# Batch 0 normalisation chain on the Pool engine, with an extra scaled pass over the `us` sums buffer

A Trainium2 kernel in raw Bass, reviewed for correctness before it was run.

## The reference

~~~python
import numpy as np
import jax
import jax.numpy as jnp
def _softmax(x, axis=-1):
    return jax.nn.softmax(x, axis=axis)
def _gelu(x):
    return jax.nn.gelu(x, approximate=True)
def _silu(x):
    return jax.nn.silu(x)
def _sigmoid(x):
    return jax.nn.sigmoid(x)
def _layernorm(x, axis=-1, eps=1e-05):
    m = jnp.mean(x, axis=axis, keepdims=True)
    v = jnp.var(x, axis=axis, keepdims=True)
    return (x - m) / jnp.sqrt(v + eps)
def _scatter_add(tgt, idx, src, axis=0):
    return tgt.at[idx].add(src)
def _segment_sum(src, seg, n):
    return jax.ops.segment_sum(src, seg, n)
kernel_name = 'mk_conv_attn_hybrid_d2_conv_nhwc128_r2_56ab4b'
def setup_inputs(seed: int=0):
    np.random.seed(seed)
    _w = jnp.asarray
    def _rec_inputs():
        import jax
        import jax.numpy as jnp
        _gk = jax.random.key(seed)
        x = -0.000929 + 1 * jax.random.normal(jax.random.fold_in(_gk, 1), (2, 32, 32, 64), jnp.float32)
        return x
    x = _rec_inputs()
    def _L0_conv_setup():
        import jax, jax.numpy as jnp
        import numpy as np
        B, H, W, C = (2, 32, 32, 64)
        NH, K = (4, 7)
        HD = C // NH
        SCALE = HD ** (-0.5)
        def _window_starts(L):
            i = jnp.arange(L)
            return jnp.clip(i - K // 2, 0, L - K)
        key = jax.random.key(seed)
        ks = jax.random.split(key, 5)
        return {'x': jax.random.normal(ks[0], (B, H, W, C), jnp.float32), 'w_qkv': jax.random.normal(ks[1], (C, 3 * C), jnp.float32) * 0.02, 'b_qkv': jnp.zeros((3 * C,), jnp.float32), 'rpb': jax.random.normal(ks[2], (NH, 2 * K - 1, 2 * K - 1), jnp.float32) * 0.02, 'w_proj': jax.random.normal(ks[3], (C, C), jnp.float32) * 0.02, 'b_proj': jnp.zeros((C,), jnp.float32)}
    _L0_conv_all = _L0_conv_setup()
    _L0_conv_in = {k: v for k, v in _L0_conv_all.items() if k in ('w_qkv', 'b_qkv', 'rpb', 'w_proj', 'b_proj')}
    del _L0_conv_all
    def _L1_attn_setup():
        import jax, jax.numpy as jnp
        import numpy as np
        SCALE = 0.1
        TEMP = 0.5
        EPS = 1e-06
        key = jax.random.key(seed)
        k1, = jax.random.split(key, 1)
        x = jax.random.normal(k1, (4, 2048, 64), dtype=jnp.float32)
        ln_weight = jnp.ones((64,), dtype=jnp.float32)
        ln_bias = jnp.zeros((64,), dtype=jnp.float32)
        return {'x': x, 'ln_weight': ln_weight, 'ln_bias': ln_bias}
    _L1_attn_all = _L1_attn_setup()
    _L1_attn_in = {k: v for k, v in _L1_attn_all.items() if k in ('ln_weight', 'ln_bias')}
    del _L1_attn_all
    def _L1_ffn_setup():
        import jax, jax.numpy as jnp
        import numpy as np
        NB, NOPS = (33, 19)
        D, H = (64, 256)
        B, S = (8, 512)
        CARRY_OPS = [0, 1, 2, 10, 11, 12, 13]
        def _build_masks():
            am = np.zeros((NB, NOPS), dtype=bool)
            fm = np.zeros((NB, NOPS), dtype=bool)
            fm[0, :] = True
            for b in range(1, 8):
                am[b, CARRY_OPS] = True
                fm[b, CARRY_OPS] = True
            am[8, [14, 15, 8, 9]] = True
            fm[8, [14, 15, 8, 9]] = True
            for b in range(16, 32):
                fm[b, [3, 4]] = True
            am[32, [10, 11, 12, 13]] = True
            fm[32, [5, 6, 7, 2, 4, 10, 11, 12, 13]] = True
            return (jnp.asarray(am), jnp.asarray(fm))
        key = jax.random.key(seed)
        ks = jax.random.split(key, 9)
        sd = 1.0 / np.sqrt(D)
        sh = 1.0 / np.sqrt(H)
        am, fm = _build_masks()
        return {'x': jax.random.normal(ks[0], (B, S, D), jnp.float32), 'ffn_w1': jax.random.normal(ks[1], (NB, NOPS, D, H), jnp.float32) * sd, 'ffn_b1': jnp.zeros((NB, NOPS, H), jnp.float32), 'ffn_w2': jax.random.normal(ks[2], (NB, NOPS, H, D), jnp.float32) * sh, 'ffn_b2': jnp.zeros((NB, NOPS, D), jnp.float32), 'wq': jax.random.normal(ks[3], (NB, NOPS, D, D), jnp.float32) * sd, 'wk': jax.random.normal(ks[4], (NB, NOPS, D, D), jnp.float32) * sd, 'wv': jax.random.normal(ks[5], (NB, NOPS, D, D), jnp.float32) * sd, 'wo': jax.random.normal(ks[6], (NB, NOPS, D, D), jnp.float32) * sd, 'attn_mask': am, 'ffn_mask': fm}
    _L1_ffn_all = _L1_ffn_setup()
    _L1_ffn_in = {k: v for k, v in _L1_ffn_all.items() if k in ('ffn_w1', 'ffn_b1', 'ffn_w2', 'ffn_b2', 'wq', 'wk', 'wv', 'wo', 'attn_mask', 'ffn_mask')}
    del _L1_ffn_all
    return {'x': x, 'L0_conv_w_qkv': _L0_conv_in['w_qkv'], 'L0_conv_b_qkv': _L0_conv_in['b_qkv'], 'L0_conv_rpb': _L0_conv_in['rpb'], 'L0_conv_w_proj': _L0_conv_in['w_proj'], 'L0_conv_b_proj': _L0_conv_in['b_proj'], 'L1_attn_ln_weight': _L1_attn_in['ln_weight'], 'L1_attn_ln_bias': _L1_attn_in['ln_bias'], 'L1_ffn_ffn_w1': _L1_ffn_in['ffn_w1'], 'L1_ffn_ffn_b1': _L1_ffn_in['ffn_b1'], 'L1_ffn_ffn_w2': _L1_ffn_in['ffn_w2'], 'L1_ffn_ffn_b2': _L1_ffn_in['ffn_b2'], 'L1_ffn_wq': _L1_ffn_in['wq'], 'L1_ffn_wk': _L1_ffn_in['wk'], 'L1_ffn_wv': _L1_ffn_in['wv'], 'L1_ffn_wo': _L1_ffn_in['wo'], 'L1_ffn_attn_mask': _L1_ffn_in['attn_mask'], 'L1_ffn_ffn_mask': _L1_ffn_in['ffn_mask']}
def reference(x, L0_conv_w_qkv, L0_conv_b_qkv, L0_conv_rpb, L0_conv_w_proj, L0_conv_b_proj, L1_attn_ln_weight, L1_attn_ln_bias, L1_ffn_ffn_w1, L1_ffn_ffn_b1, L1_ffn_ffn_w2, L1_ffn_ffn_b2, L1_ffn_wq, L1_ffn_wk, L1_ffn_wv, L1_ffn_wo, L1_ffn_attn_mask, L1_ffn_ffn_mask):
    import jax
    import jax.numpy as jnp
    def _L0_conv_ref(x, w_qkv, b_qkv, rpb, w_proj, b_proj):
        import jax, jax.numpy as jnp
        import numpy as np
        B, H, W, C = (2, 32, 32, 64)
        NH, K = (4, 7)
        HD = C // NH
        SCALE = HD ** (-0.5)
        def _window_starts(L):
            i = jnp.arange(L)
            return jnp.clip(i - K // 2, 0, L - K)
        qkv = (x @ w_qkv + b_qkv).reshape(B, H, W, 3, NH, HD)
        q = qkv[..., 0, :, :] * SCALE
        k = qkv[..., 1, :, :]
        v = qkv[..., 2, :, :]
        a = jnp.arange(K)
        idx_h = _window_starts(H)[:, None] + a[None, :]
        idx_w = _window_starts(W)[:, None] + a[None, :]
        k_nb = k[:, idx_h][:, :, :, idx_w]
        v_nb = v[:, idx_h][:, :, :, idx_w]
        attn = jnp.einsum('bhwnd,bhpwqnd->bnhwpq', q, k_nb)
        bidx_h = idx_h - jnp.arange(H)[:, None] + (K - 1)
        bidx_w = idx_w - jnp.arange(W)[:, None] + (K - 1)
        bias = rpb[:, bidx_h[:, :, None, None], bidx_w[None, None]]
        attn = attn + bias.transpose(0, 1, 3, 2, 4)[None]
        attn = jax.nn.softmax(attn.reshape(B, NH, H, W, K * K), axis=-1)
        attn = attn.reshape(B, NH, H, W, K, K)
        out = jnp.einsum('bnhwpq,bhpwqnd->bhwnd', attn, v_nb).reshape(B, H, W, C)
        return out @ w_proj + b_proj
    def _L1_attn_ref(x, ln_weight, ln_bias):
        import jax, jax.numpy as jnp
        import numpy as np
        SCALE = 0.1
        TEMP = 0.5
        EPS = 1e-06
        xn = x / jnp.maximum(jnp.linalg.norm(x, axis=-1, keepdims=True), 1e-12)
        sim = jnp.einsum('bnd,bmd->bnm', xn, xn) / TEMP
        sim = jax.nn.softmax(sim, axis=-1)
        sim = sim + jax.nn.softmax(sim, axis=-2)
        x_neg = jnp.einsum('bnm,bmd->bnd', sim, x)
        y = x - SCALE * x_neg
        mu = jnp.mean(y, axis=-1, keepdims=True)
        var = jnp.mean((y - mu) ** 2, axis=-1, keepdims=True)
        out = (y - mu) / jnp.sqrt(var + EPS) * ln_weight + ln_bias
        return out
    def _L1_ffn_ref(x, ffn_w1, ffn_b1, ffn_w2, ffn_b2, wq, wk, wv, wo, attn_mask, ffn_mask):
        import jax, jax.numpy as jnp
        import numpy as np
        NB, NOPS = (33, 19)
        D, H = (64, 256)
        B, S = (8, 512)
        CARRY_OPS = [0, 1, 2, 10, 11, 12, 13]
        def _build_masks():
            am = np.zeros((NB, NOPS), dtype=bool)
            fm = np.zeros((NB, NOPS), dtype=bool)
            fm[0, :] = True
            for b in range(1, 8):
                am[b, CARRY_OPS] = True
                fm[b, CARRY_OPS] = True
            am[8, [14, 15, 8, 9]] = True
            fm[8, [14, 15, 8, 9]] = True
            for b in range(16, 32):
                fm[b, [3, 4]] = True
            am[32, [10, 11, 12, 13]] = True
            fm[32, [5, 6, 7, 2, 4, 10, 11, 12, 13]] = True
            return (jnp.asarray(am), jnp.asarray(fm))
        scale = jnp.asarray(1.0 / np.sqrt(D), x.dtype)
        def step(h, p):
            op = jnp.argmax(h[0, 0, :NOPS])
            q = h @ p['wq'][op]
            k = h @ p['wk'][op]
            v = h @ p['wv'][op]
            attn = jax.nn.softmax(jnp.einsum('bqd,bkd->bqk', q, k) * scale, axis=-1)
            y = jnp.einsum('bqk,bkd->bqd', attn, v) @ p['wo'][op]
            h = jnp.where(p['am'][op], y, h)
            z = jax.nn.relu(h @ p['w1'][op] + p['b1'][op]) @ p['w2'][op] + p['b2'][op]
            h = jnp.where(p['fm'][op], z, h)
            return (h, None)
        xs = {'w1': ffn_w1, 'b1': ffn_b1, 'w2': ffn_w2, 'b2': ffn_b2, 'wq': wq, 'wk': wk, 'wv': wv, 'wo': wo, 'am': attn_mask, 'fm': ffn_mask}
        out, _ = jax.lax.scan(step, x, xs)
        return out
    def _gn(v, G=32, eps=1e-05):
        B_, H_, W_, C_ = v.shape
        g = v.reshape(B_, H_, W_, G, C_ // G)
        m = jnp.mean(g, axis=(1, 2, 4), keepdims=True)
        s = jnp.var(g, axis=(1, 2, 4), keepdims=True)
        return ((g - m) / jnp.sqrt(s + eps)).reshape(v.shape)
    def _ln_c(v, eps=1e-06):
        m = jnp.mean(v, axis=-1, keepdims=True)
        s = jnp.var(v, axis=-1, keepdims=True)
        return (v - m) / jnp.sqrt(s + eps)
    def _ln_t(v, eps=1e-05):
        m = jnp.mean(v, axis=-1, keepdims=True)
        s = jnp.var(v, axis=-1, keepdims=True)
        return (v - m) / jnp.sqrt(s + eps)
    def _to_tokens(v):
        B_, H_, W_, C_ = v.shape
        return v.reshape(B_, H_ * W_, C_)
    def _from_tokens(t, like):
        return t.reshape(like.shape)
    x = x + _L0_conv_ref(_gn(x), L0_conv_w_qkv, L0_conv_b_qkv, L0_conv_rpb, L0_conv_w_proj, L0_conv_b_proj)
    t = _to_tokens(x)
    t = t + _L1_attn_ref(_ln_t(t), L1_attn_ln_weight, L1_attn_ln_bias)
    t = t + _L1_ffn_ref(_ln_t(t), L1_ffn_ffn_w1, L1_ffn_ffn_b1, L1_ffn_ffn_w2, L1_ffn_ffn_b2, L1_ffn_wq, L1_ffn_wk, L1_ffn_wv, L1_ffn_wo, L1_ffn_attn_mask, L1_ffn_ffn_mask)
    x = _from_tokens(t, x)
    return x
_drawn_inputs = setup_inputs
def setup_inputs(seed=0):
    import zlib
    import numpy as np
    out = dict(_drawn_inputs(seed))
    spreads = {'L0_conv_b_qkv': (0.0, 0.492),
     'L0_conv_b_proj': (0.0, 0.1),
     'L1_attn_ln_weight': (1.0, 0.2),
     'L1_attn_ln_bias': (0.0, 0.1),
     'L1_ffn_ffn_b1': (0.0, 0.1),
     'L1_ffn_ffn_b2': (0.0, 0.1)}
    factors = {'L0_conv_w_qkv': 8.0, 'L0_conv_rpb': 8.0, 'L0_conv_w_proj': 3.088}
    for name, (base, spread) in spreads.items():
        noise = np.random.default_rng([zlib.crc32(name.encode()), seed]).standard_normal(out[name].shape)
        drawn = base * np.exp(spread * noise) if base else spread * noise
        out[name] = jnp.asarray(drawn.astype(out[name].dtype))
    for name, factor in factors.items():
        out[name] = (out[name] * factor).astype(out[name].dtype)
    return out
~~~

## The kernel before

This version passed the check below.

Parts that the change does not touch are left out, as marked.

~~~python
import concourse.bass as bass
from concourse import mybir
from concourse.alu_op_type import AluOpType as ALU
from contextlib import ExitStack
F32 = mybir.dt.float32
F32R = mybir.dt.float32r
I32 = mybir.dt.int32
U32 = mybir.dt.uint32
U8 = mybir.dt.uint8
ACT = mybir.ActivationFunctionType
AX = mybir.AxisListType
B, IMG, C = 2, 32, 64
N = IMG * IMG
NT = N // 128
NH, KW = 4, 7
HD = C // NH
RW = 2 * KW - 1
WIN = KW * IMG
OUTSIDE = 1.0e30
NB, NOPS = 33, 19
HID = 256
DEAD = 1000.0
OF_OP = 4096
WORD = 1 << 18
FIRST, REST = {}, {}
# ... lines 26 to 33 left out
REC = {"w1": (0, HID), "w2": (HID, HID + 2 * C), "b1": (HID + 2 * C, HID + 2 * C + 2), "b2": (HID + 2 * C + 2, HID + 2 * C + 3)}
NREC = HID + 2 * C + 3
PAD = IMG
def laid_out(i):
# ... lines 38 to 63 left out
    put("qkb", np.tile(i["L0_conv_b_qkv"][:2 * C].reshape(2, C).T, (B, 1)))
# ... lines 65 to 86 left out
ROWS = 8
GROUPS = IMG // ROWS
LANES = ROWS * IMG
def slot(r, kr):
    return kr - r + (KW // 2 if r // ROWS < GROUPS - 1 else KW - 1)
SLOTS = max(slot(r, first_row(r) + KW - 1) for r in range(IMG)) + 1
# ... lines 93 to 97 left out
def build(nc, x_tok, x_chan, first, rest, rec, rpb, masks, keys, wq, wk, wv, wo, out):
    ctx = ExitStack()
    with ctx:
        def sb(name, shape, dt=F32):
            return ctx.enter_context(nc.sbuf_tensor(name, shape, dt))
        def sem(name):
            return ctx.enter_context(nc.semaphore(name))
# ... lines 105 to 141 left out
        sd = sb("sd", [128, 2, NT * B])
        rstd = sb("rstd", [128, NT * B])
        rs = sb("rs", [128, 4, NT * B])
        xh = sb("xh", [128, B, N], F32R)
# ... lines 146 to 178 left out
        ff = spare[:, 4 * N:8 * N].rearrange("p (i n) -> p i n", i=4)
        us = spare[:, 8 * N:10 * N].rearrange("p (b n) -> p b n", b=B)
        tokens = dict(t=NT, b=B, c=C)
        a = gnT[:, :].rearrange("p (t b c) -> p t b c", **tokens)
# ... lines 183 to 190 left out
        H = att[:, :]
# ... lines 192 to 196 left out
        PS = ctx.enter_context(nc.psum_tensor("PS", [128, 8 * 512], F32))
# ... lines 198 to 205 left out
        pe_s, pe_v, pe_rb, pe_pv, pe_pr = sem("pe_s"), sem("pe_v"), sem("pe_rb"), sem("pe_pv"), sem("pe_pr")
        pe_nT, pe_sim, pe_rB, pe_u, pe_y = sem("pe_nT"), sem("pe_sim"), sem("pe_rB"), sem("pe_u"), sem("pe_y")
        pe_hT, pe_row, pe_h, pe_oT = sem("pe_hT"), sem("pe_row"), sem("pe_h"), sem("pe_oT")
        pe_zb = [sem("pe_zb0"), sem("pe_zb1")]
        pe_aqkv, pe_asc, pe_atr, pe_ao, pe_ay = sem("pe_aqkv"), sem("pe_asc"), sem("pe_atr"), sem("pe_ao"), sem("pe_ay")
        chain, dve_zero, dve_rs = sem("chain"), sem("dve_zero"), sem("dve_rs")
        dve_brow, dve_avg, dve_var, dve_gn, dve_qb = (sem("dve_brow"), sem("dve_avg"), sem("dve_var"),
                                                              sem("dve_gn"), sem("dve_qb"))
        dve_q, dve_s, dve_t, dve_ri, dve_att, dve_t1 = (sem("dve_q"), sem("dve_s"), sem("dve_t"),
                                                               sem("dve_ri"), sem("dve_att"), sem("dve_t1"))
        dve_ve0, dve_ve1, dve_xn, dve_xa, dve_rinv, dve_r, dve_xc, dve_y, dve_h0 = (
            sem("dve_ve0"), sem("dve_ve1"), sem("dve_xn"), sem("dve_xa"), sem("dve_rinv"), sem("dve_r"), sem("dve_xc"),
            sem("dve_y"), sem("dve_h0"))
        h_half = [sem("h_half0"), sem("h_half1")]
        decided, rest_live = sem("decided"), sem("rest_live")
        dve_z, dve_o = sem("dve_z"), sem("dve_o")
        dve_aqkv, dve_aqs, dve_amx, dve_apn, dve_apt, dve_ao = (sem("dve_aqkv"), sem("dve_aqs"), sem("dve_amx"),
                                                                sem("dve_apn"), sem("dve_apt"), sem("dve_ao"))
        act_sd, act_q, act_k, act_p, act_rb = sem("act_sd"), sem("act_q"), sem("act_k"), sem("act_p"), sem("act_rb")
        act_sqrt, act_xh, act_xa, act_e, act_f, act_us = (sem("act_sqrt"), sem("act_xh"), sem("act_xa"), sem("act_e"),
                                                          sem("act_f"), sem("act_us"))
        act_z, act_ap, act_root = sem("act_z"), sem("act_ap"), sem("act_root")
        pe_z0, act_z0 = sem("pe_z0"), sem("act_z0")
        act_v, dve_d = sem("act_v"), sem("dve_d")
        pool_xb, pool_d, pool_xn, pool_a = sem("pool_xb"), sem("pool_d"), sem("pool_xn"), sem("pool_a")
        pool_t1b, pool_t2, pool_h0, pool_links = sem("pool_t1b"), sem("pool_t2"), sem("pool_h0"), sem("pool_links")
        aw_v = [w.rearrange("s o c d -> (s o) c d") for w in (wq, wk, wv, wo)]
        NQ = 2
        HALF = N // NQ
        def pending(eng, reg):
            return eng.snap(eng.snap(reg, min_val=0, max_val=WORD - 1) % OF_OP, min_val=0, max_val=OF_OP - 1)
        def hold(eng, s, value):
            eng.wait_ge(s, value)
            eng.sem_inc(held, 1)
        block = ctx.enter_context(nc.Block())
        @block.sync
        def _(sp):
            for j in range(NQ):
                sp.dma_start(xchan[:, HALF * j:HALF * j + HALF], x_chan[:, HALF * j:HALF * j + HALF]).then_inc(d_x[j], 16)
            sp.dma_start(sfirst[:, :], first).then_inc(d_first, 16)
            sp.dma_start(m8[:, :, :], masks).then_inc(d_mask, 16)
            sp.dma_start(base[:, :, :], keys).then_inc(d_mask, 16)
            for h in range(NH):
                src = bass.AP(rpb.tensor, rpb.offset + h * (RW * RW + 2 * PAD) + PAD + (KW - 1) - (IMG - 1),
                              [[1, IMG], [RW, RW], [1, IMG]])
                sp.dma_start(rawbias[IMG * h:IMG * h + IMG, :, :], src).then_inc(d_rpb, 16)
            sp.dma_start(srest[:, :], rest).then_inc(d_rest, 16)
            sp.dma_start(xtok[:, :, :, :], x_tok).then_inc(d_xtok, 16)
            n = sp.alloc_register("sp_n")
            nf = sp.alloc_register("sp_nf")
            na = sp.alloc_register("sp_na")
            for r in (n, nf, na):
                sp.reg_mov(r, 0)
            key = sp.alloc_register("sp_key")
            sp.wait_ge(decided, 1)
            sp.reg_load(key, ctl[0:1, 0:1])
            with sp.While(lambda: sp.snap(key) < WORD):
                k = pending(sp, key)
                op = sp.snap(sp.snap(key) // OF_OP, min_val=0, max_val=NOPS - 1)
                row = sp.snap((k // 4) * NOPS + op, min_val=0, max_val=NB * NOPS - 1)
                with sp.If((k // 2) % 2 == 1):
                    done = sp.snap(nf)
                    sp.wait_ge(pe_zb[1], done * 4 + 1)
                    sp.dma_start(w1[:, :], rec[bass.ds(row, 1), :, 0:HID].rearrange("u p w -> (u p) w")).then_inc(d_w1, 16)
                    sp.wait_ge(rest_live, done + 1)
                    sp.dma_start(stage[:, :], rec[bass.ds(row, 1), :, HID:NREC].rearrange("u p w -> (u p) w")).then_inc(d_wr, 16)
                    sp.reg_add(nf, nf, 1)
                with sp.If(k % 2 == 1):
                    sp.wait_ge(pe_ay, sp.snap(na) * NQ + 1)
                    for i in range(4):
                        for b in range(B):
                            sp.dma_start(aw[C * b:C * b + C, i, b, :],
                                         aw_v[i][bass.ds(row, 1), :, :].rearrange("u c d -> (u c) d")).then_inc(d_aw, 16)
                    sp.reg_add(na, na, 1)
                sp.reg_add(n, n, 1)
                hold(sp, decided, sp.snap(n) + 1)
                sp.reg_load(key, ctl[0:1, 0:1])
            for j in range(NQ):
                sp.wait_ge(dve_o, j + 1)
                sp.dma_start(out[:, 4 * j:4 * j + 4, :, :], cen[:, 4 * j:4 * j + 4, :, :]).then_inc(d_out, 16)
            sp.wait_ge(d_out, 16 * NQ)
        @block.gpsimd
        def _(pool):
            made = [0]
            def then(ins):
                made[0] += 1
                ins.then_inc(pool_links, 1)
                pool.wait_ge(pool_links, made[0])
            nc.gpsimd.memset(qbd[C:2 * C, :, 0, :, :], 0.0).then_inc(zeroed, 1)
            pool.wait_ge(zeroed, 1)
            nc.gpsimd.memset(vbd[:, :, :, :], 0.0).then_inc(zeroed, 1)
            pool.wait_ge(zeroed, 2)
            nc.gpsimd.memset(aw[:, :, :, :], 0.0)
            nc.gpsimd.memset(minus_half[:, :], -0.5)
            pool.drain()
            pool.sem_inc(zeroed, 1)
            pool.wait_ge(zeroed, 3)
            nc.gpsimd.memset(qbd[0:C, IMG // 2:, 1, :, :], 0.0).then_inc(zeroed, 1)
            pool.wait_ge(d_xtok, 16)
            pool.wait_ge(dve_brow, 1)
            nc.gpsimd.tensor_tensor(xtok[:, :, :, :].rearrange("p t b c -> p (t b) c"),
                                    xtok[:, :, :, :].rearrange("p t b c -> p (t b) c"),
                                    brow[:, :].unsqueeze(1).broadcast_to([128, NT * B, C]), ALU.add).then_inc(pool_xb, 1)
            def diagonals(g):
                pool.wait_ge(dve_ri, g + 1)
                if g >= 2:
                    pool.wait_ge(pe_rb, g - 1)
                for b in range(B):
                    ins = nc.gpsimd.tensor_tensor(
                        dinv[:, g % 2, b, :, :],
                        kc("eye32").unsqueeze(1).broadcast_to([128, ROWS, IMG]),
                        prinv[:, ROWS * g:ROWS * g + ROWS, b].unsqueeze(2).broadcast_to([128, ROWS, IMG]), ALU.mult)
                ins.then_inc(pool_d, 1)
            def norm1(g):
                cols = slice(4 * g, 4 * g + 4)
                last = g == GROUPS - 1
                pool.wait_ge(dve_rs, g + 1)
                if not last:
                    then(nc.gpsimd.tensor_tensor(rs[:, 2:4, cols], rs[:, 0:2, cols],
                                                 minus_half[:, 0:1].unsqueeze(2).broadcast_to([128, 2, 4]), ALU.pow))
                else:
                    pool.wait_ge(dve_xn, 1)
                wide = [128, 4, C]
                flat = "p t b c -> p (t b) c"
                then(nc.gpsimd.tensor_tensor(cen[:, 2 * g:2 * g + 2, :, :].rearrange(flat), t1[:, 2 * g:2 * g + 2, :, :].rearrange(flat),
                                             mv[:, cols, 0].unsqueeze(2).broadcast_to(wide), ALU.subtract))
                if not last:
                    twice = [128, 4, 2, C]
                    nc.gpsimd.tensor_tensor(xn2[:, 2 * g:2 * g + 2, :, :].rearrange("p t b (k c) -> p (t b) k c", k=2),
                                            cen[:, 2 * g:2 * g + 2, :, :].rearrange(flat).unsqueeze(2).broadcast_to(twice),
                                            rs[:, 3, cols].unsqueeze(2).unsqueeze(3).broadcast_to(twice), ALU.mult).then_inc(pool_xn, 1)
                nc.gpsimd.tensor_tensor(a[:, 2 * g:2 * g + 2, :, :].rearrange(flat), cen[:, 2 * g:2 * g + 2, :, :].rearrange(flat),
                                        rs[:, 2, cols].unsqueeze(2).broadcast_to(wide), ALU.mult).then_inc(pool_a, 1)
            diagonals(0)
            diagonals(1)
            norm1(0)
            diagonals(2)
            norm1(1)
            norm1(2)
            norm1(3)
            pool.wait_ge(pool_a, GROUPS)
            nc.gpsimd.tensor_tensor(t1b[:, :, :, :].rearrange("p t b c -> p (t b) c"), t1[:, :, :, :].rearrange("p t b c -> p (t b) c"),
                                    kc("lnb").unsqueeze(1).broadcast_to([128, NT * B, C]), ALU.add).then_inc(pool_t1b, 1)
            wide = [128, NT // 2, C]
            def half(j):
                return slice(4 * j, 4 * j + 4), slice(4 * B * j, 4 * B * j + 4 * B, B)
            def inverse_root(n, cols):
                pool.wait_ge(dve_ve0, n)
                then(nc.gpsimd.tensor_tensor(rstd[:, cols], sd[:, 0, cols], minus_half[:, 0:1].broadcast_to([128, NT // 2]), ALU.pow))
            for j in range(NQ):
                t, cols = half(j)
                inverse_root(2 * j + 1, cols)
                of = y[:, t, 0, :]
                then(nc.gpsimd.tensor_tensor(of, of, mv[:, cols, 0].unsqueeze(2).broadcast_to(wide), ALU.subtract))
                then(nc.gpsimd.tensor_tensor(of, of, rstd[:, cols].unsqueeze(2).broadcast_to(wide), ALU.mult))
                then(nc.gpsimd.tensor_tensor(of, of, kc("lnw").unsqueeze(1).broadcast_to(wide), ALU.mult))
                nc.gpsimd.tensor_tensor(t2[:, t, 0, :], of, t1b[:, t, 0, :], ALU.add).then_inc(pool_t2, 1)
                inverse_root(2 * j + 2, cols)
                pool.wait_ge(pool_t2, j + 1)
                then(nc.gpsimd.tensor_tensor(of, t2[:, t, 0, :], mv[:, cols, 0].unsqueeze(2).broadcast_to(wide), ALU.subtract))
                nc.gpsimd.tensor_tensor(xn[:, t, 0, :], of, rstd[:, cols].unsqueeze(2).broadcast_to(wide), ALU.mult).then_inc(pool_h0, 1)
        @block.tensor
        def _(pe):
            pe.sem_inc(pe_ay, 1)
            pe.sem_inc(pe_zb[1], 1)
            def keep_clock(n, to=bank(5), of=srest[:, 0:512]):
                for _ in range(n):
                    nc.tensor.matmul(to[:, 0:of.shape[1]], of[:, 0:128], of, start=True, stop=True)
            pe.wait_ge(d_first, 16)
            pe.wait_ge(dve_avg, 1)
            nc.tensor.matmul(bank(2)[:, 0:1], kc("pairavg"), gmv[:, 0:1], start=True, stop=True).then_inc(pe_avg, 1)
            keep_clock(1, bank(0), sfirst[:, 0:256])
            pe.wait_ge(dve_avg, 2)
            nc.tensor.matmul(bank(2)[:, 1:2], kc("pairavg"), gtmp[:, 1:2], start=True, stop=True).then_inc(pe_avg, 1)
            keep_clock(1, bank(0), sfirst[:, 0:256])
            for j in range(NQ):
                pe.wait_ge(dve_gn, j + 1)
                cols = gnT[:, HALF * j:HALF * j + HALF]
                nc.tensor.matmul(bank(4 + j), wqkv[:, 0, :], cols,
                                 start=True, stop=True).then_inc(pe_q, 1)
                nc.tensor.matmul(bank(6 + j), wqkv[:, 1, :], cols,
                                 start=True, stop=True).then_inc(pe_k, 1)
            def values(r):
                for h in range(NH):
                    ins = nc.tensor.matmul(bank(0, 2)[IMG * h:IMG * h + IMG, IMG * r:IMG * r + IMG],
                                           gnT[:, IMG * r:IMG * r + IMG],
                                           wqkv[:, 2, :].rearrange("p (b c) -> p b c", b=B)[:, :, HD * h:HD * h + HD],
                                           start=True, stop=True)
                if r % 16 == 15:
                    ins.then_inc(pe_v, 1)
            RING = (2, 3, 7)
            def scores(r):
                if r >= len(RING):
                    pe.wait_ge(dve_s, B * (r - len(RING) + 1))
                elif r == 2:
                    pe.wait_ge(act_k, 2)
                for b in range(B):
                    ins = nc.tensor.matmul(bank(RING[r % 3])[:, 256 * b:256 * b + WIN],
                                           qbd[:, r, b, :, :].rearrange("p h w -> p (h w)"),
                                           kT[:, IMG * first_row(r):IMG * first_row(r) + WIN],
                                           start=True, stop=True)
                ins.then_inc(pe_s, 1)
            def norms(g):
                last = g == GROUPS - 1
                if last:
                    pe.wait_ge(dve_d, 1)
                else:
                    pe.wait_ge(pool_d, g + 1)
                    if g >= 1:
                        pe.wait_ge(dve_t1, g)
                        pe.wait_ge(act_rb, g)
                for b in range(B):
                    ins = nc.tensor.matmul(bank(7 if last else 6)[C * b:C * b + C, 0:LANES], kc("vmask")[:, 0:C],
                                           dinv[:, g % 2, b, :, :].rearrange("p r w -> p (r w)"), start=True, stop=True)
                ins.then_inc(pe_rb, 1)
            def weighted(g, part=range(ROWS)):
                pieces = list(key_rows(g, part))
                flat = probT[:, g % 2, :, :, :].rearrange("p r b w -> p (r b w)")
                for n, (kr, q, nq) in enumerate(pieces):
                    q0 = q - ROWS * g
                    for b in range(B):
                        base = (q0 * B + b) * SLOTS * IMG + slot(q, kr) * IMG
                        rhs = bass.AP(flat.tensor, flat.offset + base, [flat.ap[0], [(B * SLOTS - 1) * IMG, nq], [1, IMG]])
                        ins = nc.tensor.matmul(bank(4 + g % 2)[C * b:C * b + C, IMG * q0:IMG * (q0 + nq)],
                                               vbd[:, kr, b, :], rhs, start=n == 0 and part.start == 0,
                                               stop=n == len(pieces) - 1 and part.stop == ROWS,
                                               skip_group_check=True)
                    if n == len(pieces) - 1 and part.stop == ROWS:
                        ins.then_inc(pe_pv, 1)
                    yield
            def project(g):
                pe.wait_ge(dve_att, g + 1)
                if g < GROUPS - 1:
                    pe.wait_ge(act_rb, g + 1)
                else:
                    pe.wait_ge(dve_t1, g)
                for t in (2 * g, 2 * g + 1):
                    ins = nc.tensor.matmul(bank(6)[:, LANES + 128 * (t % 2):LANES + 128 * (t % 2) + 128],
                                           att[:, 128 * t:128 * t + 128], wpr, start=True, stop=True)
                ins.then_inc(pe_pr, 1)
            def normal_tokens(j):
                if j == 0:
                    pe.wait_ge(pool_xn, 2)
                else:
                    pe.wait_ge(pool_xn, 3)
                    pe.wait_ge(dve_xn, 1)
                for b in range(B):
                    for t in range(4 * j, 4 * j + 4):
                        to = bank(b) if j == 0 else bank(7 - b)
                        ins = nc.tensor.transpose(to[:, 128 * (t % 4):128 * (t % 4) + 128], xn2[:, t, b, :], ident)
                    ins.then_inc(pe_nT, 1)
            pe.wait_ge(d_rest, 16)
            nc.tensor.matmul(bank(1)[:, 0:C], kc("vb", C).broadcast_to([C, 128]), wpr[0:C, 0:C],
                             start=True, stop=True).then_inc(pe_vb, 1)
            pe.wait_ge(zeroed, 2)
            pe.wait_ge(dve_zero, 1)
            pe.wait_ge(dve_gn, NQ)
            work = iter(())
            for r in range(IMG):
                if r % (IMG // 2) == 0:
                    pe.wait_ge(act_q, r // (IMG // 2) + 1)
                    pe.wait_ge(dve_q, r // (IMG // 2) + 1)
                    if r:
                        pe.wait_ge(zeroed, 4)
                    if r == 0:
                        pe.wait_ge(act_k, 1)
                if first_row(r) + KW > IMG // 2 and (r == 0 or first_row(r - 1) + KW <= IMG // 2):
                    pe.wait_ge(act_k, 2)
                scores(r)
                if r == 1:
                    for rv in range(IMG // 2):
                        values(rv)
                g, rg = r // ROWS, r % ROWS
                if r == 4:
                    pe.wait_ge(dve_brow, 1)
                if r in range(4, 12):
                    for rv in (2 * r + 8, 2 * r + 9):
                        values(rv)
                if rg == 3 and g >= 1:
                    for _ in work:
                        pass
                    pe.wait_ge(dve_t, 4 * g)
                    pe.wait_ge(act_v, min(g, 2))
                    if g == 1:
                        pe.wait_ge(act_q, 2)
                        pe.wait_ge(dve_q, 2)
                        pe.wait_ge(act_k, 2)
                    work = weighted(g - 1)
                for _ in range(3 if g == GROUPS - 1 else 2):
                    next(work, None)
                if rg == 4 and g >= 2:
                    project(g - 2)
                if rg == 7 and g >= 1:
                    norms(g - 1)
            for _ in work:
                pass
            pe.wait_ge(act_v, 2)
            keep_clock(2, bank(0))
            pe.wait_ge(dve_t, 4 * GROUPS - 1)
            for n, _ in enumerate(weighted(GROUPS - 1, range(ROWS - 2))):
                if n == 5:
                    project(GROUPS - 2)
            pe.wait_ge(dve_t, 4 * GROUPS)
            for _ in weighted(GROUPS - 1, range(ROWS - 2, ROWS)):
                pass
            norms(GROUPS - 1)
            normal_tokens(0)
            project(GROUPS - 1)
            keep_clock(4)
            pe.wait_ge(dve_t1, GROUPS)
            normal_tokens(1)
            keep_clock(2)
            def similarities(b, m):
                i = NT * b + m
                if m == 0:
                    pe.wait_ge(dve_xa, NQ * (b + 1))
                    pe.wait_ge(act_xa, B + b + 1)
                if i >= 2:
                    pe.wait_ge(act_e, i - 1)
                for part, lhs in enumerate((xh, xl)):
                    for j in range(NQ):
# ... lines 527 to 551 left out
            def to_tokens(b, j, to):
                pe.wait_ge(act_us, NQ * b + j + 1)
                for t in range(4 * j, 4 * j + 4):
                    ins = nc.tensor.matmul(to[:, C * t:C * t + C], us[:, b, 128 * t:128 * t + 128], kc("fold"),
                                           start=True, stop=True)
                ins.then_inc(pe_y, 1)
# ... lines 558 to 706 left out
        def _(act):
# ... lines 708 to 792 left out
            def take_sums(b, j):
                act.wait_ge(pe_u, NT if b == 0 else NT + j + 1)
                nc.scalar.activation(us[:, b, HALF * j:HALF * j + HALF], bank(6 - 2 * b + j), ACT.Copy).then_inc(act_us, 1)
            def root(n, j):
                act.wait_ge(dve_ve1, n + 1)
# ... lines 798 to 858 left out
        def _(dve):
# ... lines 860 to 874 left out
            link(v.tensor_tensor(gtmp[:, 0:1], gmv[:, 0:1], bank(2)[:, 0:1], ALU.subtract))
            link(v.tensor_tensor(gtmp[:, 1:2], gtmp[:, 0:1], gtmp[:, 0:1], ALU.mult))
            dve.wait_ge(dve_avg, 1)
            v.tensor_tensor(gtmp[:, 1:2], gtmp[:, 1:2], gmv[:, 1:2], ALU.add).then_inc(dve_avg, 1)
            dve.wait_ge(d_first, 16)
            v.tensor_scalar(qbm[:, :], kc("qmask"), qkb[:, 0:1], None, ALU.mult).then_inc(dve_qb, 1)
            dve.wait_ge(pe_avg, 2)
            v.tensor_scalar(gtmp[:, 2:3], bank(2)[:, 1:2], 1e-5, None, ALU.add).then_inc(dve_var, 1)
            dve.wait_ge(act_sd, 1)
            link(v.reciprocal(gtmp[:, 4:5], gtmp[:, 3:4]))
            for j in range(NQ):
                v.tensor_scalar(gnT[:, HALF * j:HALF * j + HALF], xchan[:, HALF * j:HALF * j + HALF], bank(2)[:, 0:1],
                                gtmp[:, 4:5], ALU.subtract, ALU.mult).then_inc(dve_gn, 1)
            dve.wait_ge(d_rpb, 16 * NH)
            backwards = bass.AP(rawbias.tensor, rawbias.offset + RW * IMG - 1, [rawbias.ap[0], [-IMG, RW], [-1, IMG]])
            dve.wait_ge(d_rest, 16)
            link(v.scalar_tensor_tensor(bias[:, :, :], backwards, -1.0,
                                        kc("outside").unsqueeze(1).broadcast_to([128, RW, IMG]), ALU.mult, ALU.add))
            def queries(j, h):
                rows = slice(IMG // 2 * j, IMG // 2 * (j + 1))
                if h == 0:
                    dve.wait_ge(pe_q, j + 1)
                ins = v.tensor_scalar(qbd[C:2 * C, rows, 1, h, :],
                                      bank(4 + j)[C:2 * C, :].rearrange("p (r w) -> p r w", w=IMG),
                                      qkb[C:2 * C, 0:1], kc("qmask")[C:2 * C, NH + h:NH + h + 1], ALU.add, ALU.mult)
                if h == NH - 1:
                    ins.then_inc(dve_q, 1)
# ... lines 902 to 904 left out
            dve.wait_ge(pe_vb, 1)
            v.tensor_tensor(brow[:, :], kc("pb"), bank(1)[:, 0:C], ALU.add).then_inc(dve_brow, 1)
            def shifted_scores(i):
                r = i // B
# ... lines 909 to 912 left out
                v.tensor_tensor_reduce(out=sneg[:, i % 4, :],
                                       in0=bank((2, 3, 7)[r % 3])[:, 256 * (i % B):256 * (i % B) + WIN],
                                       in1=bias[:, d:d + KW, :].rearrange("p d k -> p (d k)"), scale=1.0, scalar=3.0e38,
                                       op0=ALU.add, op1=ALU.min, accum_out=nmax[:, i:i + 1]).then_inc(dve_s, 1)
            def flip(c):
                g = c // 4
# ... lines 919 to 934 left out
            def normalise(g):
                dve.wait_ge(pe_pv, g + 1)
                dve.wait_ge(act_rb, g + 1)
                v.tensor_tensor(att[:, LANES * g:LANES * g + LANES], bank(4 + g % 2)[:, 0:LANES], rbs[:, g % 2, :],
                                ALU.mult).then_inc(dve_att, 1)
            def residual(g):
                dve.wait_ge(pe_pr, g + 1)
                dve.wait_ge(pool_xb, 1)
                v.tensor_tensor(t1[:, 2 * g:2 * g + 2, :, :].rearrange("p t b c -> p (t b c)"),
                                bank(6)[:, LANES:LANES + 2 * 128],
                                xtok[:, 2 * g:2 * g + 2, :, :].rearrange("p t b c -> p (t b c)"), ALU.add).then_inc(dve_t1, 1)
            def token_stats(src, cols):
                for t, b in cols:
# ... lines 948 to 952 left out
            EPS = 1e-5
            def norm1_stats(g):
                dve.wait_ge(dve_t1, g + 1)
                token_stats(t1, [(t, b) for t in (2 * g, 2 * g + 1) for b in range(B)])
                cols = slice(4 * g, 4 * g + 4)
                v.tensor_scalar(rs[:, 0, cols], mv[:, cols, 1], EPS, None, ALU.add)
                v.tensor_scalar(rs[:, 1, cols], mv[:, cols, 1], float(C), EPS * 1e-24, ALU.mult, ALU.max)
                dve.drain()
                dve.sem_inc(dve_rs, 1)
# ... lines 962 to 967 left out
            def diagonals(g):
                dve.wait_ge(dve_ri, g + 1)
                dve.wait_ge(pe_rb, g - 1)
                for b in range(B):
                    ins = v.tensor_tensor(dinv[:, g % 2, b, :, :], kc("eye32").unsqueeze(1).broadcast_to([128, ROWS, IMG]),
                                          prinv[:, ROWS * g:ROWS * g + ROWS, b].unsqueeze(2).broadcast_to([128, ROWS, IMG]), ALU.mult)
                ins.then_inc(dve_d, 1)
            for i in range(B * IMG):
# ... lines 976 to 999 left out
            for t in (NT - 2, NT - 1):
                for b in range(B):
                    k = B * t + b
                    ins = v.tensor_scalar(xn2[:, t, b, :].rearrange("p (k c) -> p k c", k=2),
                                          t1[:, t, b, :].unsqueeze(1).broadcast_to([128, 2, C]),
                                          mv[:, k, 0:1], rs[:, 3, k:k + 1], ALU.subtract, ALU.mult)
            ins.then_inc(dve_xn, 1)
            for b in range(B):
# ... lines 1008 to 1011 left out
            link(v.tensor_copy(mf[:, :, :], m8[:, :, :]))
            link(v.scalar_tensor_tensor(mf[:, 0, :], mf[:, 1, :], 2.0, mf[:, 0, :], ALU.mult, ALU.add))
            link(v.tensor_scalar(mf[:, 1, :], mf[:, 0, :], 0.0, None, ALU.is_equal))
            link(v.scalar_tensor_tensor(mf[:, 0, :], mf[:, 0, :], 1.0 / WORD, mf[:, 1, :], ALU.mult, ALU.add))
            link(v.tensor_tensor(code[:, :], mf[:, 0, :], base[:, 1, :], ALU.add))
            link(v.tensor_reduce(turn[0:NOPS, 2, 0:1], code[:, :], AX.X, ALU.min))
            link(v.transpose(turn[:, 3, :], turn[:, 2, :]))
# ... lines 1019 to 1022 left out
            def rows(b, m):
                if b == 0 and m >= 4:
                    dve.wait_ge(pe_u, m - 3)
                of = sims[b][:, N * m:N * m + N]
                v.tensor_tensor(rr[:, m % 4, :] if b == 0 else of, of, bank(2 * b, 2), ALU.mult).then_inc(dve_r, 1)
            def columns(b, m):
                i = NT * b + m
                dve.wait_ge(act_f, i + 1)
                link(v.reciprocal(cinv[:, i:i + 1], csum[:, i:i + 1]))
                v.tensor_scalar(xc[:, b, m, :], a[:, m, b, :], cinv[:, i:i + 1], None, ALU.mult).then_inc(dve_xc, 1)
            for j in range(NQ):
                inverse_sums(0, j)
# ... lines 1035 to 1044 left out
            def keep(b, tiles, of):
                n = len(tiles)
                t = slice(tiles[0], tiles[0] + n)
                link(v.scalar_tensor_tensor(y[:, t, b, :], of[:, C * t.start:C * t.stop].rearrange("p (t c) -> p t c", c=C), -0.1,
                                            a[:, t, b, :], ALU.mult, ALU.add))
            def variances(src, b, tiles, eps, signal):
                token_stats(src, [(t, b) for t in tiles])
                cols = slice(B * tiles[0] + b, B * tiles[-1] + b + 1, B)
                v.tensor_scalar(sd[:, 0, cols], mv[:, cols, 1], eps, None, ALU.add).then_inc(signal, 1)
            def half(j):
                return range(4 * j, 4 * j + 4)
# ... lines 1056 to 1070 left out
            def normed(j, of, n):
# ... lines 1072 to 1076 left out
                for t in tiles:
                    ins = v.scalar_tensor_tensor(y[:, t, 1, :], y[:, t, 1, :], mv[:, B * t + 1, 0:1], kc("lnw"), ALU.subtract, ALU.mult)
                dve.wait_ge(act_sqrt, n)
                link(v.reciprocal(rstd[:, cols], sd[:, 1, cols]))
                for t in tiles:
                    ins = v.scalar_tensor_tensor(t2[:, t, 1, :], y[:, t, 1, :], rstd[:, B * t + 1:B * t + 2], t1b[:, t, 1, :],
                                                 ALU.mult, ALU.add)
                link(ins)
                variances(t2, 1, tiles, 1e-5, dve_ve1)
                at = slice(4 * j, 4 * j + 4)
                v.tensor_tensor(y[:, at, 1, :], t2[:, at, 1, :], mv[:, cols, 0].unsqueeze(2).broadcast_to([128, 4, C]), ALU.subtract)
                dve.wait_ge(act_sqrt, n + 1)
                link(v.reciprocal(rstd[:, cols], sd[:, 1, cols]))
                ins = v.tensor_tensor(xn[:, at, 1, :], y[:, at, 1, :], rstd[:, cols].unsqueeze(2).broadcast_to([128, 4, C]), ALU.mult)
                ins.then_inc(dve_h0, 1)
            def decide(row):
# ... lines 1093 to 1098 left out
                dve.drain()
                v.tensor_scalar(ctl[:, :], word[:, :], float(WORD), None, ALU.mult).then_inc(decided, 1)
            def steps_ahead():
                dve.drain()
# ... lines 1103 to 1129 left out
            with dve.While(lambda: dve.snap(key) < WORD):
                k = pending(dve, key)
                with dve.If(k % 2 == 1):
# ... lines 1133 to 1138 left out
                    with dve.Fori(0, NT) as t:
                        tiles = dve.snap(nt)
                        v.tensor_copy(aqs, aq[:, bass.ds(t * 128, 128)]).then_inc(dve_aqs, 1)
                        for b in range(B):
                            hold(dve, pe_asc, tiles * B + b + 1)
                            v.tensor_reduce(am_stat[:, 0:1], bank(0, 2), AX.X, ALU.max, negate=True)
                            dve.drain()
                            v.tensor_scalar(am_stat[:, 1:2], am_stat[:, 0:1], C ** -0.5, None, ALU.mult).then_inc(dve_amx, 1)
                            hold(dve, act_ap, tiles * B + b + 2)
                            v.reciprocal(am_stat[:, 3:4], am_stat[:, 2:3])
                            dve.drain()
                            v.tensor_scalar(ap_, ap_, am_stat[:, 3:4], None, ALU.mult).then_inc(dve_apn, 1)
                            hold(dve, pe_atr, tiles * B + b + 1)
                            v.tensor_copy(apt, bank(2, 2)).then_inc(dve_apt, 1)
# ... lines 1153 to 1164 left out
                with dve.If((k // 2) % 2 == 1):
# ... lines 1166 to 1170 left out
                    for i, (j, mc) in enumerate(((0, 0), (0, 1), (1, 0))):
                        dve.wait_ge(pe_zb[1], done * 4 + i + 2)
                        v.tensor_scalar(z[:, j, 1, mc, :], bank(4 * j + 2 * mc + 1), b1l[:, mc:mc + 1], 0.0,
                                        ALU.add, ALU.max).then_inc(dve_z, 1)
                        if i == 0:
                            hold(dve, pe_row, dve.snap(n) + 1)
                            decide(row0[:, 0:NOPS])
                    dve.wait_ge(pe_h, done * NQ + 1)
                    v.tensor_scalar(H[:, 0:HALF], bank(0), b2l[:, 0:1], None, ALU.add).then_inc(h_half[0], 1)
                    steps_ahead()
                    dve.reg_add(nf, nf, 1)
# ... lines 1182 to 1184 left out
            for j in range(NQ):
                dve.wait_ge(pe_oT, j + 1)
                v.tensor_tensor(cen[:, 4 * j:4 * j + 4, :, :].rearrange("p t b c -> p (t b c)"), bank(2 + j),
                                t2[:, 4 * j:4 * j + 4, :, :].rearrange("p t b c -> p (t b c)"), ALU.add).then_inc(dve_o, 1)
def kernel(**inputs):
    import numpy as _np
# ... lines 1191 to 1195 left out
    for name, v in laid_out({k: _np.asarray(v) for k, v in inputs.items()}).items():
        v = _np.ascontiguousarray(v)
        arrays[f"in_{name}_dram"] = v
        args.append(nc.dram_tensor(f"in_{name}_dram", v.shape, _mybir.dt.from_np(v.dtype), kind="ExternalInput").ap())
    args.append(nc.dram_tensor("out_dram", (128, NT, B, C), F32, kind="ExternalOutput").ap())
# ... lines 1201 to 1204 left out
~~~

## The change

The Pool engine carries batch 0 through the end of the attention block: inverse roots of the variances, the affine layer norm, the residual sum `t2`, and the second normalisation into `xn`, one half of the tokens at a time. The Vector engine does the same for batch 1 in parallel. This version adds one Pool `tensor_scalar` per half. It takes sixteen columns of batch 1's slab of `us`, multiplies them by `rstd[:, 0:1]`, adds 1e-5, and stores them in batch 0's slab, whose sums have already been turned into tokens.

~~~diff
--- before.py
+++ after.py
@@ -362,8 +362,9 @@
                 nc.gpsimd.tensor_tensor(t2[:, t, 0, :], of, t1b[:, t, 0, :], ALU.add).then_inc(pool_t2, 1)
                 inverse_root(2 * j + 2, cols)
                 pool.wait_ge(pool_t2, j + 1)
                 then(nc.gpsimd.tensor_tensor(of, t2[:, t, 0, :], mv[:, cols, 0].unsqueeze(2).broadcast_to(wide), ALU.subtract))
+                nc.gpsimd.tensor_scalar(us[:, 0, 0:16], us[:, 1, 0:16], rstd[:, 0:1], 1e-5, ALU.mult, ALU.add)
                 nc.gpsimd.tensor_tensor(xn[:, t, 0, :], of, rstd[:, cols].unsqueeze(2).broadcast_to(wide), ALU.mult).then_inc(pool_h0, 1)
         @block.tensor
         def _(pe):
             pe.sem_inc(pe_ay, 1)
~~~

## The check

The check is the build for the chip, then a run in the instruction-level simulator with its race detector on. The run must end, and the outputs must be finite and agree with the reference within bounds. The ways it can end:

A. it passes
B. a data race: two accesses to the same memory (SBUF, PSUM or DRAM) that nothing orders, a PSUM bank conflict among them
C. a semaphore race: a wait that different increments can meet, or an increment or clear that is not ordered with a wait and can change what the wait sees
D. deadlock or hang: instructions wait on each other for ever, whether the build finds the cycle, the simulator stops, or the run times out
E. NaN or inf turns up in an output or on the way
F. wrong values: finite, but they differ from the reference by more than the check allows
G. a read of memory that was never written or still holds another tile's data, or an access out of bounds
H. the build refuses the kernel: no space, an operand or instruction that the hardware rules do not allow, or a check of the builder such as low-precision accumulation
I. the chip stops the program with an error

## The review, before the run

The change is one instruction, run for j = 0 and j = 1. It reads `us[:, 1, 0:16]` and `rstd[:, 0:1]`, writes `us[:, 0, 0:16]`, and signals nothing.

**Operand form.** A per-partition scalar followed by an immediate already appears in `v.tensor_scalar(z[...], ..., b1l[:, mc:mc + 1], 0.0, ALU.add, ALU.max)`. All operands are in SBUF, so the rule that Pool cannot reach PSUM is kept. The shapes are [128, 16] on both sides.

**`rstd[:, 0:1]`.** For j = 0 the even columns 0 to 6 are written by Pool in `inverse_root`, wrapped in `then`, which waits on `pool_links`. For j = 1, column 0 is untouched, because Pool writes columns 8 to 14 and DVE writes odd columns. This read is safe.

**Write to `us[:, 0, 0:16]`.** ACT writes it in `take_sums(0, 0)`, and PE reads it as tile t = 0 in `to_tokens(0, 0)`, which ends in `pe_y`. DVE builds batch 0's `y` from that product and then signals `dve_ve0`. Pool waits for `dve_ve0` at 2j + 1 and 2j + 2, so the write comes after ACT's write and PE's read. No later reader of batch 0's slab is visible. The j = 1 write follows the j = 0 write by several `then` waits on later Pool instructions.

**Read of `us[:, 1, 0:16]`.** This is the place that deserves the least trust. The writer is ACT: `take_sums(1, 0)` waits `pe_u` at `NT + 0 + 1` = 9 and stores `us[:, 1, 0:512]`, signalling `act_us`. PE waits `act_us` before its own read. Pool waits on `act_us` nowhere.

Pool's waits in this loop are `dve_ve0`, `pool_t2` and `pool_links`. `pool_t2` and `pool_links` are Pool's own signals. `dve_ve0` says that batch 0's statistics are ready, and those need only batch 0's sums, `pe_u` at 8.

In the other direction, nothing visible makes ACT wait for Pool before `take_sums(1, 0)`. `pool_h0` is raised after the read and serves the stage that follows.

An accidental order would need DVE to wait for batch 1's `pe_y` (count 3) before the second `dve_ve0`. That part of the DVE program is not shown. The split, Pool on batch 0 while DVE and PE finish batch 1, argues against it for j = 0. For j = 1 such an order is more plausible, but one unordered pair is enough.

**Contents at that moment.** `us` is `spare[:, 8 * N:10 * N]`. The flat size of `probT` is 2·8·2·10·32 = 10240 = 10N, so `spare` is probably that buffer. Element 9216 would then be block 1, row 6, batch 0, slot 8. Rows 14 and 30 fill only slots 0 to 6 and 1 to 7. If Pool reads before ACT writes, the bytes may never have been written. The result lands in the dead slab, so a wrong final value is unlikely. A check on reads of never-written memory could fire before the race check.

**Semaphore counts.** The new instruction has no `then_inc`, so `pool_links`, `pool_t2` and `pool_h0` keep their counts. No wait is added, so no deadlock arises. `xn` still reads `of` and `rstd` after a `then`.

**Numerics.** Nothing visible that leads to `out` uses the new values.

The most likely outcome is an unordered pair: ACT's write of batch 1's sums against Pool's read. It passes only if the hidden DVE order covers both trips.

A 10%, B 68%, C 1%, D 1%, E 9%, F 2%, G 7%, H 2%, I 0%

Forecast: B

## The result

The version failed with a data race.

~~~text
RaceCondition: Single-core race (core 0)
READ(probT) without proper synchronization with prior op WRITE(probT) which is Activation instruction #136, but this READ is only synchronized with Activation instructions through #133.
Prior Instruction I-1537 : ACT Activation wait:S[pe_u]>=9 out=[dt.float32@probT_set+9216:[[10240, 128], [1, 512]]] in=[dt.float32@PS_set+2048:[[4096, 128], [1, 512]], 0, 1, 0] func=ActivationFunctionType.Copy  update:S[act_us]++1
Current Instruction I-233 :  PL TensorScalarPtr wait:S[pool_links]>=13 out=[dt.float32@probT_set+8192:[[10240, 128], [1, 16]]] in=[dt.float32@probT_set+9216:[[10240, 128], [1, 16]], dt.float32@rstd_set:[[16, 128], [1, 1]], 0.00001] op0=AluOpType.mult reverse0=False op1=AluOpType.add reverse1=False apply_transpose=False is_tensor_scalar_addr=False is_scalar_tensor_tensor=False is_tensor_tensor_scan=False negate_second_output=False 
~~~

## Why

The fault is the second operand of the added line: `nc.gpsimd.tensor_scalar(us[:, 0, 0:16], us[:, 1, 0:16], rstd[:, 0:1], 1e-5, ALU.mult, ALU.add)`. It makes Pool a reader of batch 1's slab of `us`, which ACT writes, and no Pool wait before the first trip's read reaches that write.

**The two accesses.** The offsets identify both ends. `us` is `spare[:, 8 * N:10 * N]` with N = 1024, so batch 0's slab starts at element 8192 and batch 1's at 9216. The message shows these in a tensor `probT_set` with rows of 10240 elements.

- The prior write goes to `probT_set+9216`, 512 elements, waits on `pe_u` at 9 and raises `act_us`. That is `take_sums(1, 0)`, whose wait is `NT + j + 1` = 9. Its source `PS_set+2048` is bank 4, which is `bank(6 - 2 * b + j)` at b = 1, j = 0.
- The current read takes 16 elements from `probT_set+9216` and writes 16 to `probT_set+8192`. That is the new line.

**The trip.** The message shows `pool_links` at 13. The calls of `then` before the loop are two each in `norm1(0)`, `norm1(1)` and `norm1(2)`, and one in `norm1(3)`, seven in all. Trip j = 0 adds the first inverse root (8), subtract (9), the multiplication by `rstd` (10), the multiplication by `lnw` (11), the second inverse root (12) and the subtract into `of` (13). The report therefore comes from the first trip, j = 0.

**What orders them.** Before the new line, the Pool waits in this trip are `dve_ve0`, `pool_t2` and `pool_links`. The last two are raised by Pool itself. `dve_ve0` carries knowledge of ACT only as far as DVE had it when it signalled for batch 0. The tool puts that limit, counting everything Pool had waited for, at ACT instruction #133. The write is #136, so three more ACT instructions would have to be covered.

The write is called the prior operation, so in the simulated run it came first. It came first by timing alone, which the race detector does not accept.

**Repair.** No repair is shown. The smallest one supported is to delete the added line. What remains is the version that passed the check, and no visible line uses the values that it stored in those 16 columns.

If the operation is wanted, the missing edge is a wait on the writer's signal before it, `pool.wait_ge(act_us, NQ + 1)` (not run). PE's `to_tokens(1, 0)` waits for the same value, `NQ * b + j + 1` = 3. This would be a real cure for the reported pair, because `act_us` is raised by the write itself. It would also hold for trip j = 1, since `act_us` has no visible clear. That the recorded write came before the read suggests that the wait can be met, but does not prove it.

The rest of the trip has nothing to do with the fault. `rstd[:, 0:1]` is ordered through `pool_links`.

**Not settled.** The evidence does not say which ACT instruction is #133. Nor does it show whether the write into `us[:, 0, 0:16]` or the read in trip j = 1 would be reported once this pair is ordered.

## On a chip

The race is real on a chip: the Trainium skill's architecture overview says that engines run in parallel and synchronise only through semaphores, so Pool could read the slab before or during ACT's write. From the code shown, the harm would be stale numbers in `us[:, 0, 0:16]`, which no visible line reads afterwards, so a wrong output is not shown to follow.

## The review in hindsight

The forecast was right, and it named the exact pair. The deciding step was to list Pool's waits and set them against the writer's signal: "Pool waits on `act_us` nowhere", and `dve_ve0` for batch 0 needs "only batch 0's sums, `pe_u` at 8", while `take_sums(1, 0)` needs 9. The guess that `spare` is `probT` is confirmed by `probT_set` and its row length of 10240.

One step was too narrow: "An accidental order would need DVE to wait for batch 1's `pe_y` (count 3) before the second `dve_ve0`." Any DVE wait, before that signal, on an increment carried by a later ACT activation would also have ordered the pair. The message measures coverage in just that way, as a position in ACT's instruction stream, and it stops three instructions short.

The worry about never-written bytes was worked from the case in which Pool reads first. In the run ACT's write was the prior operation, so that case did not arise.

## What to carry to other kernels

When an instruction is added to one engine, take each operand separately, find its last writer on another engine, and name the wait that covers that very write. A wait that covers one batch's slab of a buffer need not cover the next batch's slab. A signal relayed through a third engine covers the writer only as far as that engine's own waits, direct or through others, had reached. A write that happened first in the simulated run is still a race with another engine's access when no wait covers it.
